# A change to a kernel

A Trainium2 kernel in raw Bass. Each change is traced through the code before it is run; then its result is given, and at the end why.

## The inputs

The reference program's inputs, by name, type and shape:

~~~text
x: float32 [2, 1024, 256]
ctx_1024: float32 [2, 77, 256]
fside_1x16xSxS2_0: float32 [1, 16, 1024, 77]
mask_Bx1x1xS2_ff0: float32 [2, 1, 1, 77]
L0_attn_Wq: float32 [256, 256]
L0_attn_Wk: float32 [256, 256]
L0_attn_Wv: float32 [256, 256]
L0_attn_Wff: float32 [256, 256]
L0_attn_bff: float32 [256]
L0_xattn_Wq: float32 [256, 1024]
L0_xattn_Wk: float32 [256, 1024]
L0_xattn_Wv: float32 [256, 1024]
L0_xattn_Wo: float32 [1024, 256]
L0_xattn_bo: float32 [256]
L0_ffn_ln_g: float32 [256]
L0_ffn_ln_b: float32 [256]
L0_ffn_attn_w: float32 [256, 256]
L0_ffn_attn_b: float32 [256]
L0_ffn_gate_w: float32 [256, 8]
L0_ffn_w1: float32 [8, 256, 1024]
L0_ffn_b1: float32 [8, 1024]
L0_ffn_w2: float32 [8, 1024, 256]
L0_ffn_b2: float32 [8, 256]
L0_ffn_next_w: float32 [256, 256]
L0_ffn_next_b: float32 [256]
L1_attn_adj_rows: int32 [32768]
L1_attn_adj_cols: int32 [32768]
L1_attn_adj_vals: float32 [32768]
L1_attn_wq: float32 [256, 64]
L1_attn_wk: float32 [256, 64]
L1_attn_wv_w: float32 [256, 256]
L1_attn_wv_b: float32 [256]
L1_attn_qkv_w: float32 [256, 1536]
L1_attn_out_w: float32 [512, 256]
L1_attn_out_b: float32 [256]
L1_attn_conv_w: float32 [8, 1, 33, 1]
L1_xattn_Wq: float32 [256, 1024]
L1_xattn_Wk: float32 [256, 1024]
L1_xattn_Wv: float32 [256, 1024]
L1_xattn_Wo: float32 [1024, 256]
L1_ffn_Wg: float32 [8, 256, 256]
L1_ffn_Wu: float32 [8, 256, 256]
L1_ffn_Wd: float32 [8, 256, 256]
L1_ffn_Wr: float32 [256, 8]
L1_ffn_temperature: float32 [1]
~~~

## The kernel

This version passes the check below. Parts that the changes do not touch are left out, as marked.

~~~python
from contextlib import ExitStack
import numpy as np
import concourse.bass as bass
from concourse import mybir
F32 = mybir.dt.float32
F32R = mybir.dt.float32r
BF16 = mybir.dt.bfloat16
I32 = mybir.dt.int32
ALU = mybir.AluOpType
ACT = mybir.ActivationFunctionType
AX = mybir.AxisListType.X
class Signal:
    def __init__(self, sem, raised=0):
        self.sem, self.raised, self.base, self.step = sem, raised, raised, 1
    def up(self):
        self.raised += self.step
        return self.sem, self.step
    def take(self, step):
        self.base, self.step = self.raised, step
# ... lines 20 to 24 left out
    def __init__(self, e, order):
        self.e, self.order, self.passed = e, order, {}
    def wait_ge(self, signal, n):
        self.wait_value(signal, signal.base + n * signal.step)
# ... lines 29 to 32 left out
    def step(self, ins, signal=None):
        signal = signal or self.order
        ins.then_inc(*signal.up())
        self.wait_ge(signal, signal.count)
# ... lines 37 to 40 left out
    def __init__(self, nc, ctx, A):
        self.nc, self.ctx, self.A = nc, ctx, A
        self.idle = [Signal(ctx.enter_context(nc.semaphore(f"s{i}"))) for i in range(150)]
        self.taken = []
        orders = [self.lasting() for _ in range(5)]
        self.pe, self.dve, self.act, self.pool, self.sp = [
            Engine(e, o) for e, o in zip((nc.tensor, nc.vector, nc.scalar, nc.gpsimd, nc.sync), orders)]
        self.orders = orders
        self.ends = []
    def lasting(self, step=1):
        return self.idle.pop(0).take(step)
    def semaphore_for(self, step=1):
# ... lines 53 to 55 left out
    def signals(self, n, step=1):
        return [self.semaphore_for(step) for _ in range(n)]
    def landing(self):
        return self.semaphore_for(16)
# ... lines 60 to 63 left out
    def behind(self, engine):
        for s, value in self.ends:
            engine.wait_value(s, value)
# ... lines 67 to 73 left out
    def sb(self, c, name, shape, dt=F32):
        return c.enter_context(self.nc.sbuf_tensor(name, shape, dt))
def mm(pe, o, l, r, first=True, last=True):
    return pe.e.matmul(o, l, r, start=first, stop=last, skip_group_check=True)
def tt(v, o, a, b, op):
    return v.e.tensor_tensor(o, a, b, op)
def ts(v, o, a, s1, s2, op0, op1):
    if op1 is None:
        return v.e.tensor_scalar(o, a, s1, None, op0)
    return v.e.tensor_scalar(o, a, s1, s2, op0, op1)
def sst(v, o, a, s, b, op0, op1):
    return v.e.scalar_tensor_tensor(out=o, in0=a, scalar=s, in1=b, op0=op0, op1=op1)
def red(v, o, i, op):
    return v.e.tensor_reduce(o, i, AX, op)
def raw(ap):
    return ap.bitcast(F32) if ap.dtype == F32R else ap
def dma(q, o, i):
    return q.e.dma_start(raw(o), raw(i))
def numbered(jobs):
    n, out = {}, {}
    for job in jobs:
        n[job[0]] = out[job] = n.get(job[0], 0) + 1
    return out
class Edges:
# ... lines 98 to 100 left out
    def __init__(self, K, c):
        self.K = K
        nc, sb = K.nc, K.sb
        self.adj = nc.dram_tensor("adj", [1024 * 1024 + 128, 1], F32, kind="Internal").ap()
        self.kdram = nc.dram_tensor("adj_key", [256, 128], F32, kind="Internal").ap()
        self.EE, self.IXE = K.EE, K.IXE
        self.KC = sb(c, "e_KC", [128, 256])
        self.VP = sb(c, "e_VP", [128, 256, 5], BF16)
        self.KR = sb(c, "e_KR", [128, 2, self.NB, 128])
        self.GP = sb(c, "e_GP", [128, 2])
        self.TH = sb(c, "e_TH", [128, 2])
        self.PL = sb(c, "e_PL", [128, 4])
        self.EQ = sb(c, "e_EQ", [128, self.RING, self.NB, 128], BF16)
        self.EP = sb(c, "e_EP", [128, 256, 5])
        self.EF = sb(c, "e_EF", [128, 64])
        self.EA = sb(c, "e_EA", [128, 64])
        self.own = sb(c, "e_own", [128, 1])
        self.zt = sb(c, "e_zt", [128, 256])
        with ExitStack() as early:
            self.ER = sb(early, "e_ER", [128, 2, 128], I32)
            self.EC = sb(early, "e_EC", [128, 2, 128], I32)
            self.EV = sb(early, "e_EV", [128, 2, 128])
            self.EH = sb(early, "e_EH", [128, 2, 128])
            self.EL = sb(early, "e_EL", [128, 2, 128])
            self.EG = sb(early, "e_EG", [128, 2, 128])
        self.edges_in = K.lasting(16)
        self.key_dve, self.key_out, self.turn_pe = K.lasting(), K.lasting(16), K.lasting()
        self.kc_dve, self.vp_dve, self.consts = K.lasting(), K.lasting(), K.lasting()
        self.place_dve, self.power_act = K.lasting(), K.lasting()
        self.keys_in = [K.lasting(16) for _ in range(2)]
        self.equal_pool, self.sum_pe, self.part_act = [K.lasting() for _ in range(3)]
        self.ready_dve, self.zero_pool, self.zero_out = K.lasting(), K.lasting(), K.lasting(16)
        self.added = [K.lasting(16) for _ in range(2)]
        self.sent = 0
# ... lines 135 to 158 left out
        ins = ts(v, self.PL[:, 2:3], self.PL[:, 0:1], 64.0, None, ALU.is_lt, None)
# ... lines 160 to 164 left out
        ins = ts(v, self.PL[:, 2:3], self.PL[:, 2:3], 2.0 ** 100, None, ALU.mult, None)
# ... lines 166 to 183 left out
        ins = ts(v, self.GP[:, 1:2], self.PL[:, 0:1], -log4, 95 * log4, ALU.mult, ALU.add)
# ... lines 185 to 189 left out
    def edges_sp(self, sp):
        A = self.K.A
# ... lines 192 to 248 left out
        for _ in range(n):
# ... lines 250 to 264 left out
def norm_dve(K, v, k, src, dst, var_dve, sd_act, done):
    st = K.stt[:, k % 4, :]
# ... lines 267 to 271 left out
def norm_act(K, s, k, n, var_dve, sd_act):
    st = K.stt[:, k % 4, :]
    s.wait_ge(var_dve, n)
    s.e.activation(st[:, 9:10], st[:, 7:8], ACT.Sqrt, bias=K.epsc[:, 0:1]).then_inc(*sd_act.up())
def stats_dve(K, v, var_dve, sd_act, before):
    SA = K.SA
    for i in range(16):
        before(i)
        ins = v.e.bn_stats(SA[:, i, 0:6], K.X[:, i, :])
    v.step(ins)
    for i in range(16):
        ins = v.e.bn_aggr(SA[:, i, 6:8], SA[:, i, 0:6])
    ins.then_inc(*var_dve.up())
    v.wait_ge(sd_act, var_dve.count)
    v.step(v.e.reciprocal(SA[:, :, 8], SA[:, :, 9]))
def stats_act(K, s, n, var_dve, sd_act):
    s.wait_ge(var_dve, n)
    s.e.activation(K.SA[:, :, 9], K.SA[:, :, 7], ACT.Sqrt, bias=K.epsc[:, 0:1]).then_inc(*sd_act.up())
def standard(K, v, i, dst):
    return v.e.tensor_scalar(dst, K.X[:, i, :], K.SA[:, i, 6:7], K.SA[:, i, 8:9], ALU.subtract, ALU.mult)
def stage_a(K, block):
    A, X, XT, ident, bank = K.A, K.X, K.XT, K.ident, K.bank
    pe, v, s, g, sp = K.pe, K.dve, K.act, K.pool, K.sp
    c = ExitStack()
    sb = K.sb
    NP = 7
    PB = [sb(c, f"a_P{i}", [128, 2, 512]) for i in range(NP)]
# ... lines 299 to 302 left out
    QS = [sb(c, f"a_QS{i}", [128, 2, 1024], F32R) for i in range(3)]
    KS = [sb(c, f"a_KS{i}", [128, 2, 1024], F32R) for i in range(3)]
    HL = K.HL
# ... lines 306 to 308 left out
    WL = [PB[NP - 2 + i][:, 0, :].rearrange("p (k n) -> p k n", k=2) for i in range(2)]
    WP = [sb(c, f"a_{n}", [128, 2, 256]) for n in ("WQ", "WK")]
    WV = sb(c, "a_WV", [128, 2, 256])
# ... lines 312 to 330 left out
    cx_in, ct_pe, ct_act = K.landing(), K.semaphore_for(), K.semaphore_for()
    ou_act, sel_pe, rb_dve, rq_dve, out_pe, out_dve, var_dve, sd_act, norm_done, xn_pe, xn_act = K.signals(11)
# ... lines 333 to 335 left out
    def schedule():
# ... lines 337 to 369 left out
        for i in range(16):
            at(1, i, "bias", i)
        for i in range(8):
            at(8, (9 + 2 * i if i < 4 else 9 + 3 * i), "out", 0, i)
            at(10, 2 * i + 2, "norm", i)
            at(10, 2 * i + 4, "turn", i)
        at(10, 0, "root", 0)
        step = 4
# ... lines 378 to 381 left out
        yield "m", 0
        for j in range(10):
            yield "s", 1, j
            yield from between.get(16 + j, ())
# ... lines 386 to 399 stand in the diff
                    yield "pv", u - 1, 7
# ... lines 401 to 408 stand in the diff
                        yield "spread", u - 1
                    if n == 7:
                        yield "recip", u - 1
                    if n == 11:
                        yield "scale", u - 1
# ... lines 414 to 425 left out
        yield "scale", 15
# ... lines 427 to 429 left out
        for i in range(4, 8):
            yield "out", 1, i
            yield "norm", 4 + i
            yield "turn", 4 + i
        yield "root", 2
        for i in range(12, 16):
            yield "norm", i
            yield "turn", i
    jobs = list(schedule())
    nth = numbered(jobs)
    place, couples, singles = {("edges",): 7}, 0, 0
    for job in jobs:
        if job[0] in ("s", "out") or job[:3] == ("prep", 0, 0) or job == ("scale", 15):
            place[job] = 2 * (couples % 2)
            couples += 1
        elif job[0] in ("st", "xt", "prep", "prep_v", "turn", "ctx", "m") or job[0] == "sums":
# ... lines 446 to 448 left out
    for job in jobs:
# ... lines 450 to 456 left out
    def tensor(_):
# ... lines 458 to 461 left out
        for job in jobs:
# ... lines 463 to 471 left out
            elif kind == "prep":
                b, gi, half, which = a
                W = WP[which]
# ... lines 475 to 479 left out
                mm(pe, bank(bk), W[:, 1, gi * 128:gi * 128 + 128], XT[:, 1, src], False, True).then_inc(*prep_pe.up())
# ... lines 481 to 575 left out
    def vector(_):
# ... lines 577 to 586 left out
        for job in jobs:
            kind, *a = job
            bk = place.get(job)
            if kind == "prep":
                b, gi, half, which = a
                H, L = HL[2 * which], HL[2 * which + 1]
                cols = slice(half * 512, half * 512 + 512)
# ... lines 594 to 623 left out
            elif kind == "scale" and a[0] == 15:
# ... lines 625 to 627 left out
                for h in range(2):
                    cols = slice(256 * h, 256 * h + 256)
# ... lines 630 to 651 left out
    def stack(q, k, part):
# ... lines 653 to 657 left out
        S, parts = ((QS, (0, 1, 0)), (KS, (2, 2, 3)))[part % 2]
# ... lines 659 to 661 left out
    def scalar(_):
        s.wait_ge(eps_pool, 1)
        for job in jobs:
# ... lines 665 to 674 left out
            elif kind == "prep":
                b, gi, half, which = a
                cols = slice(half * 512, half * 512 + 512)
# ... lines 678 to 732 left out
        g.step(g.e.affine_select(out=ident[:, :], in_=ident[:, :], compare_op=ALU.not_equal, fill=1.0, base=0,
                                 pattern=[[-1, 128]], channel_multiplier=1), ident_pool)
# ... lines 735 to 741 left out
        g.step(g.e.affine_select(out=sel[:, :].rearrange("p (a b) -> p a b", a=4),
                                 in_=sel[:, :].rearrange("p (a b) -> p a b", a=4),
                                 compare_op=ALU.not_equal, fill=1.0, base=-16, pattern=[[-32, 4], [0, 32]],
                                 channel_multiplier=1), sel_pool)
        for job in jobs:
# ... lines 747 to 773 left out
        def load(n, W, landed):
            dma(sp, W, A[n].rearrange("(c p) n -> p c n", p=128)).then_inc(*landed.up())
# ... lines 776 to 784 left out
        for job in jobs:
# ... lines 786 to 842 left out
    def __init__(self, K, WQ, WK, WV=None, WO=None):
        self.WQ, self.WK, self.WV, self.WO = WQ, WK, WV, WO
        self.wq_in, self.wk_in, self.wv_in, self.wo_in = [K.lasting(16) for _ in range(4)]
    def load(self, sp, A, which, name):
        if which in "qk":
            W, landed = (self.WQ, self.wq_in) if which == "q" else (self.WK, self.wk_in)
            for k in range(2):
                dma(sp, W[k], A[name][128 * k:128 * k + 128, :]).then_inc(*landed.up())
        else:
            W, landed = (self.WV, self.wv_in) if which == "v" else (self.WO, self.wo_in)
            dma(sp, W, A[name].rearrange("(c p) n -> p c n", p=128)).then_inc(*landed.up())
def stage_ctx(K, block, pre, scale, W, first):
    A, X, XT, CT, bank = K.A, K.X, K.XT, K.CT, K.bank
    pe, v, s, g, sp = K.pe, K.dve, K.act, K.pool, K.sp
    E = K.edges
    c = ExitStack()
    sb = K.sb
# ... lines 860 to 878 left out
    st = sb(c, pre + "st", [128, 2, 3, 16])
# ... lines 880 to 883 left out
    kp_pe, kp_dve, vp_pe, vp_act, wt_pe, wt_dve, wt_act, m_pe, m_dve, m_act = K.signals(10)
    u_pe, u_dve, u_act, s_pe, sub_dve, max_dve, exp_act, p_dve, turn_pe, turn_act = K.signals(10)
    wo_pe, y_dve, yb_dve, bm_pool, xt_pe, xt_act, var_dve, sd_act = K.signals(8)
# ... lines 887 to 891 left out
    def schedule():
        if not first:
            for q in range(3):
                yield "vt", q
            for q in range(4):
                yield "u", 0, q
        for q in range(3):
            yield "k", q
        for q in range(4):
            yield "wt", q
        for k in range(2):
            for q in range(3):
                yield "m", k, q
        for i in range(16 + lag):
            if i < 16:
                yield "scores", i
            if i == 0 and first:
                for q in range(3):
                    yield "vt", q
                for q in range(4):
                    yield "u", 0, q
            if 1 <= i < 17:
                yield "turn", i - 1
            if i < 16:
                yield "exp", i
                yield "soft", i
            if i < 2:
                yield "u", 1, 2 * i
                yield "u", 1, 2 * i + 1
            if 2 <= i < 18:
                yield "out", i - 2
                if not first and i % 4 == 1:
                    yield "norm", (i - 2) // 4
            if i >= lag:
                yield "xt", i - lag
    jobs = list(schedule())
    nth = numbered(jobs)
    place, n = {}, 0
    for job in jobs:
        if job[0] in ("k", "wt", "vt"):
# ... lines 932 to 947 left out
        for job in jobs:
# ... lines 949 to 1054 left out
        for job in jobs:
# ... lines 1056 to 1134 left out
    def scalar(_):
        K.behind(s)
        for job in jobs:
# ... lines 1138 to 1149 left out
            elif kind == "m":
                k, q = a
                s.wait_ge(m_pe, nth[job])
                s.e.copy(*moved(k, q, 1, bk)).then_inc(*m_act.up())
            elif kind == "u":
# ... lines 1155 to 1157 left out
                s.e.copy(*united(nth[job] - 1, 1, bk)).then_inc(*u_act.up())
            elif kind == "exp":
                i, = a
                ss = SS[i % 2]
                if first:
                    s.wait_ge(sub_dve, 3 * (i + 1))
                    s.e.activation(ss[:, :, :], ss[:, :, :], ACT.Exp, scale=scale).then_inc(*exp_act.up())
# ... lines 1165 to 1170 left out
            elif kind == "turn":
# ... lines 1172 to 1179 left out
                s.e.copy(PT[:, i % 2, 8, :], bank(5)[:, 0:128]).then_inc(*turn_act.up())
                s.e.copy(PT[0:80, i % 2, 9, :], bank(5)[0:80, 128:256]).then_inc(*turn_act.up())
            elif kind == "xt":
                i, = a
                s.wait_ge(xt_pe, i + 1)
                s.e.copy(XT[:, :, i * 128:i * 128 + 128], halves(bank(7)[:, 0:256])).then_inc(*xt_act.up())
            elif kind == "norm":
                q, = a
                four = slice(4 * (q % 2), 4 * (q % 2) + 4)
                s.wait_ge(var_dve, q + 1)
                s.e.activation(st8[:, four, 9], st8[:, four, 7], ACT.Sqrt, bias=K.epsc[:, 0:1]).then_inc(*sd_act.up())
    def gpsimd(_):
        K.behind(g)
        for job in jobs:
# ... lines 1194 to 1196 left out
            elif kind == "scores" and not first:
# ... lines 1198 to 1202 left out
                g.step(tt(g, BM[i % 2][:, :, :], FB[:, i % 8, :, :], MB[:, i // 8, :].unsqueeze(1).broadcast_to([128, 16, 77]),
                   ALU.add), bm_pool)
    def sync(_):
        def bias(*tiles):
            for i in tiles:
                dma(sp, FB[:, i, :, :], A["fside_1x16xSxS2_0"][0, :, 128 * i:128 * i + 128, :].rearrange(
                    "h q s -> q h s")).then_inc(*bias_in[i].up())
        K.behind(sp)
        if first:
            dma(sp, K.ZB[:, :], A["L0_xattn_bo"].rearrange("(o d) -> o d", o=1).broadcast_to([128, 256])).then_inc(*bo_in.up())
            W.load(sp, A, "v", "L0_xattn_Wv")
            W.load(sp, A, "o", "L0_xattn_Wo")
        else:
            dma(sp, MB[:, :, :], A["mask_Bx1x1xS2_ff0"].rearrange("b o u s -> (o u) b s").broadcast_to(
                [128, 2, 77])).then_inc(*mask_in.up())
            bias(0, 1)
        for job in jobs:
            kind, *a = job
            if kind == "u":
# ... lines 1222 to 1225 left out
                    UU[:, q, :, :]).then_inc(*u_out[q].up())
                if q == 3:
                    for landed in u_out:
                        sp.wait_ge(landed, b + 1)
                    dma(sp, UO[:, b, 0:9, :], udram[b, 0:1152, :].rearrange("(c p) d -> p c d", p=128)).then_inc(*u_in[b].up())
# ... lines 1231 to 1236 stand in the diff
    A, X, XT, ident, bank = K.A, K.X, K.XT, K.ident, K.bank
    pe, v, s, g, sp = K.pe, K.dve, K.act, K.pool, K.sp
    E = K.edges
    c = ExitStack()
    sb = K.sb
    NP = 5
# ... lines 1243 to 1250 left out
    PB = [sb(c, f"c_P{i}", [128, 2, 512]) for i in range(NP)]
# ... lines 1252 to 1269 left out
    st_pe, st_act, pv_pe, acc_dve, acc_pool, sum_pe, sr_act, rq_dve, rb_dve, ou_act, ot_pool = K.signals(11)
    xv_pe, xv_act, v_pe, v_act, v_dve = K.signals(5)
    wo_pe, wo_dve, var_dve, sd_act, norm_done, xt_pe, xt_act = K.signals(7)
    W = 32
    def direct(w):
        return w % 16 == 15
    def schedule():
# ... lines 1277 to 1280 left out
        for b in range(2):
# ... lines 1282 to 1301 left out
            for w in range(16 * b, 16 * b + 16):
                first = w == 16 * b
# ... lines 1304 to 1364 left out
    jobs = list(schedule())
# ... lines 1366 to 1370 left out
    def tensor(_):
# ... lines 1372 to 1376 left out
        for job in jobs:
# ... lines 1378 to 1414 left out
            elif kind == "st":
# ... lines 1416 to 1418 left out
                cols = slice(kt * 128, kt * 128 + 128)
# ... lines 1420 to 1487 left out
    def vector(_):
        K.behind(v)
        for job in jobs:
            kind, *a = job
            if kind == "prep_k":
                P, half = a
                cols = slice(half * 512, half * 512 + 512)
# ... lines 1495 to 1561 left out
        for job in jobs:
# ... lines 1563 to 1625 left out
        for job in jobs:
# ... lines 1627 to 1648 left out
        def load(name, W, landed):
            dma(sp, W, A[name].rearrange("(c p) n -> p c n", p=128)).then_inc(*landed.up())
        for job in jobs:
# ... lines 1652 to 1686 left out
def row(K, name, n=256):
    return K.A[name].rearrange("(o d) -> o d", o=1).broadcast_to([128, n])
def stage_f(K, block):
    A, X, XT, bank = K.A, K.X, K.XT, K.bank
    pe, v, s, g, sp = K.pe, K.dve, K.act, K.pool, K.sp
    c = ExitStack()
    sb = K.sb
# ... lines 1694 to 1700 left out
    HT = [sb(c, f"f_HT{i}", [128, 8, 256]) for i in range(2)]
# ... lines 1702 to 1704 left out
    CC = sb(c, "f_CC", [128, 84])
# ... lines 1706 to 1708 left out
    cc_pe, cc_dve, var_dve, sd_act, n_dve, nt_pe, nt_act = K.signals(7)
    a_pe, a_dve, at_dve, gt_pe, gt_act = K.signals(5)
    h_pe, h_act, y_pe, y_dve, o_pe, o_dve, gelu_act, sum_dve = K.signals(8)
    x_dve, xt_pe, xt_act, xl_dve = K.signals(4)
# ... lines 1713 to 1868 left out
        def load(name, W, landed):
            dma(sp, W, A[name].rearrange("(c p) n -> p c n", p=128)).then_inc(*landed.up())
# ... lines 1871 to 1889 left out
    def __init__(self, K, c):
        sb = K.sb
        self.WA = sb(c, "d_WA", [128, 2, 1536])
        self.WOUT = sb(c, "d_WOUT", [128, 4, 256])
        self.WVW = sb(c, "d_WVW", [128, 2, 256])
        self.WQK = sb(c, "d_WQK", [128, 2, 128])
        self.TT = sb(c, "d_TT", [128, 8, 160])
        self.VBB = sb(c, "d_VBB", [128, 256])
        self.OBB = sb(c, "d_OBB", [128, 256])
        self.XL = sb(c, "d_XL", [128, 2, 128])
        self.K = K
    def load(self, sp, A, landed):
        for name, W in (("L1_attn_qkv_w", self.WA[:, :, :]), ("L1_attn_wv_w", self.WVW[:, :, :]),
                        ("L1_attn_out_w", self.WOUT[:, :, :]), ("L1_attn_wq", self.WQK[:, :, 0:64]),
                        ("L1_attn_wk", self.WQK[:, :, 64:128])):
            dma(sp, W, A[name].rearrange("(c p) n -> p c n", p=128)).then_inc(*landed.up())
        dma(sp, self.TT[:, :, :], A["conv_toeplitz"]).then_inc(*landed.up())
        dma(sp, self.VBB[:, :], row(self.K, "L1_attn_wv_b")).then_inc(*landed.up())
        dma(sp, self.OBB[:, :], row(self.K, "L1_attn_out_b")).then_inc(*landed.up())
def stage_d(K, block, W1, tiles):
    A, X, XT, bank = K.A, K.X, K.XT, K.bank
    pe, v, s, g, sp = K.pe, K.dve, K.act, K.pool, K.sp
# ... lines 1912 to 1916 left out
    sb = K.sb
# ... lines 1918 to 1938 left out
    WQ, WK, WV, WO = tiles
# ... lines 1940 to 1946 left out
    wt_pe, wt_act, wt_dve, l_pe, l_act, lb_dve, fill_pool, i4_dve, bo_pool = K.signals(9)
    a2_pe, a2s_dve, a2e_act, a2_dve, col_pe, rm_dve, rmt_pe, inv_dve, sc_pe, sc_dve, at_pe, at_dve, z0_dve = K.signals(13)
    xz_pe, xzT_pe, xzT_act, t7_dve, p15_pe, t15_dve, p13_pe, t13_dve, z_pe, zT_pe, z_dve, zT_act = K.signals(12)
# ... lines 1950 to 2005 left out
        for it in range(6):
# ... lines 2007 to 2034 left out
    jobs = list(schedule())
    nth = numbered(jobs)
    place, n = {}, 4
    for job in jobs:
        if job[0] in ("wt", "v", "m", "b", "s3", "t3", "w3", "s1", "t1", "o"):
# ... lines 2040 to 2042 left out
        elif job[0] in ("e", "et", "qk", "adj"):
# ... lines 2044 to 2060 left out
        for job in jobs:
# ... lines 2062 to 2279 left out
        for job in jobs:
# ... lines 2281 to 2418 left out
    def scalar(_):
        K.behind(s)
        for job in jobs:
# ... lines 2422 to 2427 left out
            elif kind == "l":
                w, = a
                s.wait_ge(l_pe, w + 1)
                s.e.activation(LL[w][:, :, :], bank(w).rearrange("p (a n) -> p a n", a=4), ACT.Copy,
                               scale=1.0 / 16 if w else 1.0 / 128).then_inc(*l_act.up())
# ... lines 2433 to 2520 left out
def stage_gate(K, block, EN, VB, al):
    X, XT, SA, bank = K.X, K.XT, K.SA, K.bank
    pe, v, s, g, sp = K.pe, K.dve, K.act, K.pool, K.sp
    c = ExitStack()
    SG = K.sb(c, "d_SG", [128, 4, 256])
    NM = K.sb(c, "d_NM", [128, 8])
    sig_act, sq_act, dif_dve, mul_dve, mul_pool, mix_dve, var_dve, sd_act, rs_dve = K.signals(9)
    x_act, x_dve, xt_pe, xt_act, xt_dve = K.signals(5)
    def mixed(engine, i):
        engine.wait_ge(mul_pool if i % 2 else mul_dve, i // 2 + 1)
    def tensor(_):
        K.behind(pe)
        for i in range(16):
            if i < 8:
                pe.wait_ge(x_act, i + 1)
            else:
                pe.wait_ge(x_dve, i - 7)
# ... lines 2538 to 2541 left out
    def vector(_):
        K.behind(v)
        def roots(k):
            tiles = slice(8 * k, 8 * k + 8)
            v.wait_ge(sd_act, k + 1)
# ... lines 2547 to 2549 left out
        for n in range(19):
            if n < 16:
                sst(v, EN[:, n, :], VB[:, n, :], al[:, 0, n % 8:n % 8 + 1], EN[:, n, :], ALU.mult,
                    ALU.subtract).then_inc(*dif_dve.up())
# ... lines 2554 to 2558 left out
            if 2 <= n < 18:
                i = n - 2
                mixed(v, i)
                sst(v, X[:, i, :], EN[:, i, :], 2.0, X[:, i, :], ALU.mult, ALU.add).then_inc(*mix_dve.up())
            if n > 2:
# ... lines 2564 to 2567 left out
                if i % 8 == 7:
                    ins.then_inc(*var_dve.up())
            if n == 12:
                roots(0)
                sst(v, NM[:, :], SA[:, 0:8, 6], -1.0, SA[:, 0:8, 8], ALU.mult, ALU.mult).then_inc(*rs_dve.up())
        roots(1)
        for i in range(8, 16):
            standard(K, v, i, X[:, i, :]).then_inc(*x_dve.up())
            if i > 9 and i % 2:
                t = i - 2
                v.wait_ge(xt_pe, t + 1)
                v.e.tensor_copy(XT[:, :, t * 128:t * 128 + 128], halves(bank(2 + t % 4)[:, 0:256])).then_inc(*xt_dve.up())
        v.wait_ge(xt_pe, 16)
        v.e.tensor_copy(XT[:, :, 15 * 128:16 * 128], halves(bank(2 + 15 % 4)[:, 0:256])).then_inc(*xt_dve.up())
    def scalar(_):
        K.behind(s)
        for i in range(16):
# ... lines 2585 to 2587 left out
            s.e.activation(sg, VB[:, i, :], ACT.Sigmoid, scale=al[:, 1, i % 8:i % 8 + 1]).then_inc(*sig_act.up())
            s.wait_ge(sig_act, i + 1)
            s.e.activation(sg, sg, ACT.Square).then_inc(*sq_act.up())
        for k in range(2):
            tiles = slice(8 * k, 8 * k + 8)
            s.wait_ge(var_dve, k + 1)
            s.e.activation(SA[:, tiles, 9], SA[:, tiles, 7], ACT.Sqrt, bias=K.epsc[:, 0:1]).then_inc(*sd_act.up())
            if k == 0:
                s.wait_ge(rs_dve, 1)
                for i in range(8):
                    s.e.activation(X[:, i, :], X[:, i, :], ACT.Identity, bias=NM[:, i:i + 1],
                                   scale=SA[:, i, 8:9]).then_inc(*x_act.up())
# ... lines 2600 to 2604 left out
    def turned(i):
        s.wait_ge(xt_pe, i + 1)
        s.e.copy(XT[:, :, i * 128:i * 128 + 128], halves(bank(2 + i % 4)[:, 0:256])).then_inc(*xt_act.up())
    def gpsimd(_):
        K.behind(g)
        for i in range(1, 16, 2):
            g.wait_ge(sq_act, i + 1)
            g.wait_ge(dif_dve, i + 1)
            g.step(tt(g, EN[:, i, :], EN[:, i, :], SG[:, i % 4, :], ALU.mult), mul_pool)
    def sync(_):
# ... lines 2615 to 2712 stand in the diff
        summed = v.mark(red(v, rs[:, 0, :], r3("w"), ALU.add))
# ... lines 2714 to 2725 stand in the diff
        v.step(ts(v, rs[:, 0, :], rs[:, 0, :], 1e-8, None, ALU.is_lt, None))
        pick = rs[:, 0, :].unsqueeze(2).broadcast_to([128, 16, 8])
        tt(v, r3("fb"), r3("fb"), pick, ALU.mult)
        v.step(tt(v, r3("z"), r3("w"), pick, ALU.mult))
# ... lines 2730 to 2781 stand in the diff
        g.step(g.e.affine_select(out=LT[:, :, :], in_=LT[:, :, :], compare_op=ALU.is_ge, fill=1.0, base=0, pattern=[[-1, 8], [1, 8]],
# ... lines 2783 to 2798 stand in the diff
    K.run(block, tensor, vector, scalar, gpsimd, sync)
    c.close()
def build(nc, A, out):
    with ExitStack() as ctx:
        K = Kernel(nc, ctx, A)
        PS = ctx.enter_context(nc.psum_tensor("PS", [128, 4096], F32))
        K.bank = lambda i, n=1: PS[:, 512 * i:512 * (i + n)]
        K.X = K.sb(ctx, "X", [128, 16, 256])
        K.XT = K.sb(ctx, "XT", [128, 2, 2048])
        K.ident = K.sb(ctx, "ident", [128, 128])
        K.epsc = K.sb(ctx, "epsc", [128, 1])
        K.onesf = K.sb(ctx, "onesf", [128, 128])
        K.ZB = K.sb(ctx, "ZB", [128, 256])
        K.stt = K.sb(ctx, "stt", [128, 4, 16])
        K.LS = K.sb(ctx, "LS", [128, 4, 256])
        K.SA = K.sb(ctx, "SA", [128, 16, 10])
        K.CT = K.sb(ctx, "CT", [128, 2, 154])
        K.EE = K.sb(ctx, "e_EE", [128, 256])
        K.IXE = K.sb(ctx, "e_IX", [128, 256], I32)
        parts = ExitStack()
        K.HL = [K.sb(parts, f"a_{n}", [128, 1024], F32R) for n in ("QH", "QL", "KH", "KL")]
        QH, QL, KH, KL = [t[:, :].bitcast(F32) for t in K.HL]
        K.W0 = Weights(K, (QH, QL), (KH, KL))
        ectx = ExitStack()
        K.edges = Edges(K, ectx)
        with nc.Block() as block:
            stage_a(K, block)
            ectx.close()
            K.W0.WV = K.sb(parts, "b_WV", [128, 2, 1024])[:, :, :]
            K.W0.WO = K.sb(parts, "b_WO", [128, 8, 256])[:, :, :]
            stage_ctx(K, block, "b_", 0.125, K.W0, True)
            stage_c(K, block)
            parts.close()
            last = ExitStack()
# ... lines 2833 to 2846 stand in the diff
    import concourse.bacc as _bacc
    from concourse.bass_utils import run_bass_kernel_spmd as _run
    nc = _bacc.Bacc("TRN2", target_bir_lowering=False, num_devices=1)
    arrays, A = {}, {}
    for name in inputs:
        if name in _UNUSED:
            continue
        if name == "L1_attn_conv_w":
# ... lines 2855 to 2860 left out
            A["conv_toeplitz"] = nc.dram_tensor("in_conv", a.shape, F32, kind="ExternalInput").ap()
# ... lines 2862 to 2870 left out
        A[key] = nc.dram_tensor(f"in_{key}", a.shape, mybir.dt.from_np(a.dtype), kind="ExternalInput").ap()
# ... lines 2872 to 2875 left out
~~~

## The check

Each version is built for the chip and then run in the instruction-level simulator with its race detector on. The run must end, and the outputs must be finite and agree with the reference within bounds. A version can fail by a data race, a semaphore race, a deadlock, NaN or inf, wrong values, a read of memory that it has not written, or a refusal by the build. The simulator fills memory that was never written with NaN and refuses most reads of bytes that still belong to an earlier tile.

## Change 1, to the kernel above

~~~diff
--- before.py
+++ after.py
@@ -386,14 +386,13 @@
         for u in range(16):
             for n in range(16):
                 yield "st", u, n, 0
-                if n % 2 == 0:
-                    yield "st", u, n, 1
                 if n < 6 and u + 1 < 16:
                     yield "s", u + 1, n + 10
                 if n >= 6 and u + 2 < 16:
                     yield "s", u + 2, n - 6
                 if n == 5 and u + 1 < 16:
                     yield "row", u + 1
+                yield "st", u, n, 1
                 if n == 8 and u + 1 < 16:
                     yield "m", u + 1
                 if n == 1 and u:
@@ -401,8 +400,6 @@
                     yield "turn_ou", u - 1
                 if n > 1 and n % 2:
                     yield "pv", u, n // 2 - 1
-                if n % 2:
-                    yield "st", u, n, 1
                 yield from late.get((u, n), ())
                 if u:
                     if n == 3:
@@ -1231,6 +1228,12 @@
                     dma(sp, UO[0:80, b, 9, :], udram[b, 1152:1232, :]).then_inc(*u_in[b].up())
                     if not first:
                         bias(*((4, 5, 6, 7) if b else (2, 3)))
+        if not first:
+            sp.wait_ge(wt_pe, 4)
+            sp.wait_ge(kp_pe, 3)
+            K.experts.load_router(sp, A)
+            for e in range(2):
+                K.experts.load(sp, A, e)
     K.run(block, tensor, vector, scalar, gpsimd, sync)
     c.close()
 def stage_c(K, block):
@@ -2615,98 +2618,119 @@
         K.behind(sp)
     K.run(block, tensor, vector, scalar, gpsimd, sync)
     c.close()
+class Experts:
+    def __init__(self, K, tiles):
+        WQ, WK, WV, WO = [t[:, :, :].rearrange("p a n -> p (a n)") for t in tiles]
+        self.raw = [t[:, 0:1536].rearrange("p (w k n) -> p w k n", w=3, k=2) for t in (WQ, WK)]
+        self.WR = WQ[:, 1536:1552].rearrange("p (k n) -> p k n", k=2)
+        self.TE = WQ[:, 1552:1554]
+        self.SL = WV[:, 0:1024].rearrange("p (i n) -> p i n", i=2)
+        self.PR = [t.rearrange("p (i n) -> p i n", i=2) for t in (WV[:, 1024:2048], WO[:, 0:1024])]
+        self.R8 = WO[:, 1024:2048].rearrange("p (a b c) -> p a b c", a=16, b=8)
+        self.w_in = [K.lasting(16) for _ in range(2)]
+        self.wr_in = K.lasting(16)
+    def load(self, sp, A, e):
+        for w, n in enumerate(("L1_ffn_Wg", "L1_ffn_Wu", "L1_ffn_Wd")):
+            dma(sp, self.raw[e % 2][:, w, :, :], A[n][e].rearrange("(c p) n -> p c n", p=128)).then_inc(*self.w_in[e % 2].up())
+    def load_router(self, sp, A):
+        dma(sp, self.WR, A["L1_ffn_Wr"].rearrange("(c p) n -> p c n", p=128)).then_inc(*self.wr_in.up())
+        dma(sp, self.TE[:, 0:1],
+            A["L1_ffn_temperature"].rearrange("(o d) -> o d", o=1).broadcast_to([128, 1])).then_inc(*self.wr_in.up())
 def stage_h(K, block, out):
-    A, X, XT, bank = K.A, K.X, K.XT, K.bank
+    A, X, XT, SA, bank = K.A, K.X, K.XT, K.SA, K.bank
     pe, v, s, g, sp = K.pe, K.dve, K.act, K.pool, K.sp
+    Q = K.experts
     c = ExitStack()
     sb = K.sb
-    WG = [sb(c, f"h_WG{i}", [128, 2, 256]) for i in range(2)]
-    WU = [sb(c, f"h_WU{i}", [128, 2, 256]) for i in range(2)]
-    WD = [sb(c, f"h_WD{i}", [128, 2, 256]) for i in range(2)]
-    XH = sb(c, "h_XH", [128, 2, 2048], F32R)
-    XLo = sb(c, "h_XL", [128, 2, 2048], F32R)
-    WH = [sb(c, f"h_WH{i}", [128, 2, 2, 256], F32R) for i in range(2)]
-    WL = [sb(c, f"h_WL{i}", [128, 2, 2, 256], F32R) for i in range(2)]
-    WR = sb(c, "h_WR", [128, 2, 8])
-    TE = sb(c, "h_TE", [128, 2])
+    WH = sb(c, "h_WH", [128, 8, 3, 2, 256], F32R)
+    WL = sb(c, "h_WL", [128, 8, 3, 2, 256], F32R)
+    XH = [sb(c, f"h_XH{i}", [128, 2, 512], F32R) for i in range(2)]
+    XLo = [sb(c, f"h_XL{i}", [128, 2, 512], F32R) for i in range(2)]
+    HH = [sb(c, f"h_HH{i}", [128, 2, 512], F32R) for i in range(2)]
+    HL = [sb(c, f"h_HL{i}", [128, 2, 512], F32R) for i in range(2)]
     R = {n: sb(c, "h_" + n, [128, 16, 8]) for n in ("inh", "dist", "w", "fb", "z", "rank")}
-    R8 = [sb(c, f"h_R8{i}", [128, 16, 8, 8]) for i in range(2)]
+    R8 = [Q.R8, K.LS[:, :, :].rearrange("p a (b c d) -> p (a b) c d", b=4, c=8)]
     LT = sb(c, "h_LT", [128, 8, 8])
     rs = sb(c, "h_rs", [128, 2, 16])
-    SL = sb(c, "h_SL", [128, 2, 512])
-    HT = [sb(c, f"h_HT{i}", [128, 2, 512]) for i in range(2)]
-    wr_in, te_in, out_in = [K.landing() for _ in range(3)]
-    w_in = [K.landing() for _ in range(2)]
+    NM = sb(c, "h_NM", [128, 4])
+    SL, PR, TE, WR = Q.SL, Q.PR, Q.TE, Q.WR
+    out_in = K.landing()
     wh_act, wl_dve, xh_act, xl_dve, lt_pool, r_pe, z_dve, inh_act = K.signals(8)
     cen_dve, abs_act, w_act, fb_act, route_dve = K.signals(5)
-    up_pe, silu_act, ht_dve, down_pe, acc_dve, var_dve, sd_act, x_dve = K.signals(8)
+    up_pe, silu_act, pr_dve, hh_act, hl_dve, down_pe, acc_dve = K.signals(7)
+    var_dve, sd_act, nm_dve, x_dve, x_act = K.signals(5)
     CENTER, LOWER, UPPER = float(np.exp(-1.0)), float(0.5 - np.log(4.0 / 3.0)), 0.5
-    jobs = [(e, tb) for e in range(8) for tb in range(4)]
+    def schedule():
+        yield "split_w", 0, 0
+        yield "split_x", 0
+        yield "split_w", 0, 1
+        yield "route",
+        for n in range(33):
+            tb, e = divmod(n, 8)
+            if n < 32:
+                yield "up", n
+                if n == 0:
+                    yield "split_w", 0, 2
+                if n == 1:
+                    yield "weigh",
+            if n:
+                yield "down", n - 1
+            if n < 7:
+                for w in range(3):
+                    yield "split_w", n + 1, w
+            if e == 5 and tb < 3:
+                yield "split_x", tb + 1
+            if n == 26:
+                yield "norm", 0
+        yield "norm", 1
+    jobs = list(schedule())
+    split = {job: n for n, job in enumerate([job for job in jobs if job[0] == "split_w"], 1)}
     def r3(n):
         return R[n][:, :, :]
     def tensor(_):
         K.behind(pe)
-        pe.wait_ge(wr_in, 1)
-        for i in range(16):
-            for k in range(2):
-                ins = mm(pe, bank(7)[:, 8 * i:8 * i + 8], XT[:, k, 128 * i:128 * i + 128], WR[:, k, :], k == 0, k == 1)
-        ins.then_inc(*r_pe.up())
-        for n in range(33):
-            if n < 32:
-                e, tb = jobs[n]
+        for job in jobs:
+            kind, *a = job
+            if kind == "route":
+                pe.wait_ge(Q.wr_in, 2)
+                for i in range(16):
+                    for k in range(2):
+                        ins = mm(pe, bank(7)[:, 8 * i:8 * i + 8], XT[:, k, 128 * i:128 * i + 128], WR[:, k, :], k == 0, k == 1)
+                ins.then_inc(*r_pe.up())
+            elif kind == "up":
+                n, = a
+                tb, e = divmod(n, 8)
                 for i in range(2):
                     for w in range(2):
                         bk = w + 2 * i
-                        pe.wait_ge(wl_dve, 2 * (e + 1))
+                        pe.wait_ge(wl_dve, split["split_w", e, w])
                         pe.wait_ge(xl_dve, tb + 1)
                         if n:
-                            pe.wait_ge(ht_dve if w else silu_act, 2 * n - 1 + i)
+                            pe.wait_ge(pr_dve if w else silu_act, 2 * n - 1 + i)
                         parts = [(W, x, k) for k in range(2) for W, x in ((WH, XH), (WL, XH), (WH, XLo))]
                         for q, (W, x, k) in enumerate(parts):
-                            ins = mm(pe, bank(bk), W[e % 2][:, w, k, 128 * i:128 * i + 128], x[:, k, 512 * tb:512 * tb + 512],
-                                     q == 0, q == 5)
+                            ins = mm(pe, bank(bk), W[:, e, w, k, 128 * i:128 * i + 128], x[tb % 2][:, k, :], q == 0, q == 5)
                         ins.then_inc(*up_pe.up())
-            if n:
-                e, tb = jobs[n - 1]
+            elif kind == "down":
+                n, = a
+                tb, e = divmod(n, 8)
+                pe.wait_ge(wl_dve, split["split_w", e, 2])
+                pe.wait_ge(hl_dve, 2 * (n + 1))
                 for i in range(4):
-                    pe.wait_ge(ht_dve, 2 * n)
-                    if n > 1:
-                        pe.wait_ge(acc_dve, 4 * (n - 2) + i + 1)
+                    if n:
+                        pe.wait_ge(acc_dve, 4 * (n - 1) + i + 1)
                     elif i == 3:
                         pe.wait_ge(z_dve, 1)
-                    for k in range(2):
-                        ins = mm(pe, bank(4 + i)[:, 0:256], HT[(n - 1) % 2][:, k, 128 * i:128 * i + 128], WD[e % 2][:, k, :],
-                                 k == 0, k == 1)
+                    parts = [(h, W, k) for k in range(2) for h, W in ((HH, WH), (HH, WL), (HL, WH))]
+                    for q, (h, W, k) in enumerate(parts):
+                        ins = mm(pe, bank(4 + i)[:, 0:256], h[n % 2][:, k, 128 * i:128 * i + 128], W[:, e, 2, k, :], q == 0, q == 5)
                     ins.then_inc(*down_pe.up())
-    def split_dve(e):
-        for i, W in ((0, WG), (1, WU)):
-            v.wait_ge(wh_act, 2 * e + i + 1)
-            tt(v, WL[e % 2][:, i, :, :], W[e % 2][:, :, :], WH[e % 2][:, i, :, :].bitcast(F32), ALU.subtract).then_inc(*wl_dve.up())
-    def split_act(e):
-        for i, W in ((0, WG), (1, WU)):
-            s.wait_ge(w_in[e % 2], 3 * (e // 2 + 1))
-            if e > 1:
-                s.wait_ge(up_pe, 16 * (e - 1))
-            s.e.copy(WH[e % 2][:, i, :, :], W[e % 2][:, :, :]).then_inc(*wh_act.up())
     def share(n, k):
         v.step(red(v, rs[:, k, :], r3(n), ALU.add))
         v.step(ts(v, rs[:, k, :], rs[:, k, :], 1e-8, None, ALU.max, None))
         v.step(v.e.reciprocal(rs[:, k, :], rs[:, k, :]))
         return tt(v, r3(n), r3(n), rs[:, k, :].unsqueeze(2).broadcast_to([128, 16, 8]), ALU.mult)
-    def vector(_):
-        K.behind(v)
-        split_dve(0)
-        for tb in range(4):
-            cols = slice(512 * tb, 512 * tb + 512)
-            v.wait_ge(xh_act, tb + 1)
-            tt(v, XLo[:, :, cols], XT[:, :, cols], XH[:, :, cols].bitcast(F32), ALU.subtract).then_inc(*xl_dve.up())
-        v.wait_ge(te_in, 1)
-        v.step(v.e.reciprocal(TE[:, 1:2], TE[:, 0:1]))
-        v.wait_ge(r_pe, 1)
-        ts(v, r3("z"), bank(7)[:, 0:128].rearrange("p (a n) -> p a n", n=8), TE[:, 1:2], None, ALU.mult,
-           None).then_inc(*z_dve.up())
-        v.wait_ge(inh_act, 1)
-        ts(v, r3("dist"), r3("inh"), CENTER, None, ALU.subtract, None).then_inc(*cen_dve.up())
+    def weigh_dve():
         v.wait_ge(w_act, 1)
         v.step(sst(v, r3("w"), r3("inh"), LOWER, r3("w"), ALU.is_ge, ALU.mult))
         v.step(sst(v, r3("w"), r3("inh"), UPPER, r3("w"), ALU.is_le, ALU.mult))
@@ -2714,12 +2738,12 @@
         a = R["fb"][:, :, :].unsqueeze(2).broadcast_to([128, 16, 8, 8])
         b_ = R["fb"][:, :, :].unsqueeze(3).broadcast_to([128, 16, 8, 8])
         v.wait_ge(fb_act, 1)
-        tt(v, R8[0][:, :, :, :], a, b_, ALU.is_gt)
-        v.step(tt(v, R8[1][:, :, :, :], a, b_, ALU.is_equal))
+        tt(v, R8[0], a, b_, ALU.is_gt)
+        v.step(tt(v, R8[1], a, b_, ALU.is_equal))
         v.wait_ge(lt_pool, 1)
-        v.step(tt(v, R8[1][:, :, :, :], R8[1][:, :, :, :], LT[:, :, :].unsqueeze(1).broadcast_to([128, 16, 8, 8]), ALU.mult))
-        v.step(tt(v, R8[0][:, :, :, :], R8[0][:, :, :, :], R8[1][:, :, :, :], ALU.add))
-        v.step(red(v, r3("rank"), R8[0][:, :, :, :], ALU.add))
+        v.step(tt(v, R8[1], R8[1], LT[:, :, :].unsqueeze(1).broadcast_to([128, 16, 8, 8]), ALU.mult))
+        v.step(tt(v, R8[0], R8[0], R8[1], ALU.add))
+        v.step(red(v, r3("rank"), R8[0], ALU.add))
         v.step(sst(v, r3("fb"), r3("rank"), 2.0, r3("fb"), ALU.is_lt, ALU.mult))
         v.step(share("fb", 1))
         v.wait_ge(v.order, summed)
@@ -2730,52 +2754,116 @@
         v.step(tt(v, r3("w"), r3("w"), r3("z"), ALU.subtract))
         v.step(tt(v, r3("w"), r3("w"), r3("fb"), ALU.add))
         share("w", 0).then_inc(*route_dve.up())
-        for n in range(33):
-            if n < 32:
+    def tiles_of(k):
+        return range(12, 16) if k else range(12)
+    def vector(_):
+        K.behind(v)
+        for job in jobs:
+            kind, *a = job
+            if kind == "split_w":
+                e, w = a
+                v.wait_ge(wh_act, split[job])
+                tt(v, WL[:, e, w, :, :], Q.raw[e % 2][:, w, :, :], WH[:, e, w, :, :].bitcast(F32),
+                   ALU.subtract).then_inc(*wl_dve.up())
+            elif kind == "split_x":
+                tb, = a
+                v.wait_ge(xh_act, tb + 1)
+                tt(v, XLo[tb % 2][:, :, :], XT[:, :, 512 * tb:512 * tb + 512], XH[tb % 2][:, :, :].bitcast(F32),
+                   ALU.subtract).then_inc(*xl_dve.up())
+            elif kind == "route":
+                v.wait_ge(Q.wr_in, 2)
+                v.step(v.e.reciprocal(TE[:, 1:2], TE[:, 0:1]))
+                v.wait_ge(r_pe, 1)
+                ts(v, r3("z"), bank(7)[:, 0:128].rearrange("p (a n) -> p a n", n=8), TE[:, 1:2], None, ALU.mult,
+                   None).then_inc(*z_dve.up())
+                v.wait_ge(inh_act, 1)
+                ts(v, r3("dist"), r3("inh"), CENTER, None, ALU.subtract, None).then_inc(*cen_dve.up())
+            elif kind == "weigh":
+                weigh_dve()
+            elif kind == "up":
+                n, = a
                 for i in range(2):
                     v.wait_ge(silu_act, 2 * n + i + 1)
                     v.wait_ge(up_pe, 4 * n + 2 * i + 2)
                     if n > 1:
-                        v.wait_ge(down_pe, 4 * (n - 1))
-                    tt(v, HT[n % 2][:, i, :], bank(1 + 2 * i), SL[:, i, :], ALU.mult).then_inc(*ht_dve.up())
-            if n % 4 == 1 and n // 4 + 1 < 8:
-                split_dve(n // 4 + 1)
-            if n:
-                e, tb = jobs[n - 1]
+                        v.wait_ge(hh_act, 2 * (n - 1))
+                    tt(v, PR[n % 2][:, i, :], bank(1 + 2 * i), SL[:, i, :], ALU.mult).then_inc(*pr_dve.up())
+                for i in range(2):
+                    v.wait_ge(hh_act, 2 * n + i + 1)
+                    tt(v, HL[n % 2][:, i, :], PR[n % 2][:, i, :], HH[n % 2][:, i, :].bitcast(F32),
+                       ALU.subtract).then_inc(*hl_dve.up())
+            elif kind == "down":
+                n, = a
+                tb, e = divmod(n, 8)
                 v.wait_ge(route_dve, 1)
                 for i in range(4):
                     t = 4 * tb + i
-                    v.wait_ge(down_pe, 4 * (n - 1) + i + 1)
-                    if n > 4:
-                        v.wait_ge(acc_dve, 4 * (n - 5) + i + 1)
+                    v.wait_ge(down_pe, 4 * n + i + 1)
+                    if e:
+                        v.wait_ge(acc_dve, 4 * (n - 1) + i + 1)
                     sst(v, X[:, t, :], bank(4 + i)[:, 0:256], R["w"][:, t, e:e + 1], X[:, t, :], ALU.mult,
                         ALU.add).then_inc(*acc_dve.up())
-        v.wait_ge(acc_dve, 128)
-        stats_dve(K, v, var_dve, sd_act, lambda i: None)
-        for i in range(16):
-            standard(K, v, i, X[:, i, :]).then_inc(*x_dve.up())
+            elif kind == "norm":
+                k, = a
+                tiles = tiles_of(k)
+                for i in tiles:
+                    v.wait_ge(acc_dve, 128 if k else 96)
+                    ins = v.e.bn_stats(SA[:, i, 0:6], X[:, i, :])
+                v.step(ins)
+                for i in tiles:
+                    ins = v.e.bn_aggr(SA[:, i, 6:8], SA[:, i, 0:6])
+                ins.then_inc(*var_dve.up())
+                v.wait_ge(sd_act, k + 1)
+                v.step(v.e.reciprocal(SA[:, tiles.start:tiles.stop, 8], SA[:, tiles.start:tiles.stop, 9]))
+                if k:
+                    sst(v, NM[:, :], SA[:, 12:16, 6], -1.0, SA[:, 12:16, 8], ALU.mult, ALU.mult).then_inc(*nm_dve.up())
+                for i in tiles:
+                    if not k or i % 2 == 0:
+                        standard(K, v, i, X[:, i, :]).then_inc(*x_dve.up())
     def scalar(_):
         K.behind(s)
-        split_act(0)
-        for tb in range(4):
-            cols = slice(512 * tb, 512 * tb + 512)
-            s.e.copy(XH[:, :, cols], XT[:, :, cols]).then_inc(*xh_act.up())
-        s.wait_ge(z_dve, 1)
-        s.e.activation(r3("inh"), r3("z"), ACT.Sigmoid).then_inc(*inh_act.up())
-        s.wait_ge(cen_dve, 1)
-        s.e.activation(r3("dist"), r3("dist"), ACT.Abs).then_inc(*abs_act.up())
-        s.wait_ge(abs_act, 1)
-        s.e.activation(r3("w"), r3("dist"), ACT.Exp, scale=-1.0 / 0.1).then_inc(*w_act.up())
-        s.e.activation(r3("fb"), r3("dist"), ACT.Exp, scale=-1.0 / 0.3).then_inc(*fb_act.up())
-        for n in range(32):
-            for i in range(2):
-                s.wait_ge(up_pe, 4 * n + 2 * i + 1)
-                if n:
-                    s.wait_ge(ht_dve, 2 * (n - 1) + i + 1)
-                s.e.activation(SL[:, i, :], bank(2 * i), ACT.Silu).then_inc(*silu_act.up())
-            if n % 4 == 1 and n // 4 + 1 < 8:
-                split_act(n // 4 + 1)
-        stats_act(K, s, 1, var_dve, sd_act)
+        for job in jobs:
+            kind, *a = job
+            if kind == "split_w":
+                e, w = a
+                s.wait_ge(Q.w_in[e % 2], 3 * (e // 2 + 1))
+                s.e.copy(WH[:, e, w, :, :], Q.raw[e % 2][:, w, :, :]).then_inc(*wh_act.up())
+            elif kind == "split_x":
+                tb, = a
+                if tb > 1:
+                    s.wait_ge(up_pe, 32 * (tb - 1))
+                s.e.copy(XH[tb % 2][:, :, :], XT[:, :, 512 * tb:512 * tb + 512]).then_inc(*xh_act.up())
+            elif kind == "route":
+                s.wait_ge(z_dve, 1)
+                s.e.activation(r3("inh"), r3("z"), ACT.Sigmoid).then_inc(*inh_act.up())
+                s.wait_ge(cen_dve, 1)
+                s.e.activation(r3("dist"), r3("dist"), ACT.Abs).then_inc(*abs_act.up())
+                s.wait_ge(abs_act, 1)
+                s.e.activation(r3("w"), r3("dist"), ACT.Exp, scale=-1.0 / 0.1).then_inc(*w_act.up())
+                s.e.activation(r3("fb"), r3("dist"), ACT.Exp, scale=-1.0 / 0.3).then_inc(*fb_act.up())
+            elif kind == "up":
+                n, = a
+                for i in range(2):
+                    s.wait_ge(up_pe, 4 * n + 2 * i + 1)
+                    if n:
+                        s.wait_ge(pr_dve, 2 * (n - 1) + i + 1)
+                    s.e.activation(SL[:, i, :], bank(2 * i), ACT.Silu).then_inc(*silu_act.up())
+                for i in range(2):
+                    s.wait_ge(pr_dve, 2 * n + i + 1)
+                    if n > 1:
+                        s.wait_ge(down_pe, 4 * (n - 1))
+                    s.e.copy(HH[n % 2][:, i, :], PR[n % 2][:, i, :]).then_inc(*hh_act.up())
+            elif kind == "norm":
+                k, = a
+                tiles = tiles_of(k)
+                s.wait_ge(var_dve, k + 1)
+                s.e.activation(SA[:, tiles.start:tiles.stop, 9], SA[:, tiles.start:tiles.stop, 7], ACT.Sqrt,
+                               bias=K.epsc[:, 0:1]).then_inc(*sd_act.up())
+                if k:
+                    s.wait_ge(nm_dve, 1)
+                    for i in (13, 15):
+                        s.e.activation(X[:, i, :], X[:, i, :], ACT.Identity, bias=NM[:, i - 12:i - 11],
+                                       scale=SA[:, i, 8:9]).then_inc(*x_act.up())
     def gpsimd(_):
         K.behind(g)
         g.step(g.e.memset(LT[:, :, :], 0.0))
@@ -2783,16 +2871,13 @@
                           channel_multiplier=0), lt_pool)
     def sync(_):
         K.behind(sp)
-        dma(sp, WR[:, :, :], A["L1_ffn_Wr"].rearrange("(c p) n -> p c n", p=128)).then_inc(*wr_in.up())
-        dma(sp, TE[:, 0:1], A["L1_ffn_temperature"].rearrange("(o d) -> o d", o=1).broadcast_to([128, 1])).then_inc(*te_in.up())
-        for e in range(8):
-            if e > 1:
-                sp.wait_ge(down_pe, 16 * (e - 1))
-                sp.wait_ge(wl_dve, 2 * (e - 1))
-            for n, W in (("L1_ffn_Wg", WG), ("L1_ffn_Wu", WU), ("L1_ffn_Wd", WD)):
-                dma(sp, W[e % 2][:, :, :], A[n][e].rearrange("(c p) n -> p c n", p=128)).then_inc(*w_in[e % 2].up())
+        for e in range(2, 8):
+            sp.wait_ge(wl_dve, split["split_w", e - 2, 2])
+            Q.load(sp, A, e)
         for i in range(4):
-            sp.wait_ge(x_dve, 4 * (i + 1))
+            sp.wait_ge(x_dve, 4 * (i + 1) if i < 3 else 14)
+            if i == 3:
+                sp.wait_ge(x_act, 2)
             dma(sp, out.rearrange("b (t p) d -> p (b t) d", p=128)[:, 4 * i:4 * i + 4, :],
                 X[:, 4 * i:4 * i + 4, :]).then_inc(*out_in.up())
         sp.wait_ge(out_in, 4)
@@ -2833,14 +2918,15 @@
             WQ, WK, WV = [K.sb(last, "g_" + n, [128, 2, 1024]) for n in ("WQ", "WK", "WV")]
             WO = K.sb(last, "g_WO", [128, 8, 256])
             W1 = Weights(K, (WQ[:, 0, :], WQ[:, 1, :]), (WK[:, 0, :], WK[:, 1, :]), WV[:, :, :], WO[:, :, :])
+            K.experts = Experts(K, (WQ, WK, WV, WO))
             ahead = ExitStack()
             K.ahead = Ahead(K, ahead)
             stage_f(K, block)
             stage_d(K, block, W1, (WQ, WK, WV, WO))
             ahead.close()
             stage_ctx(K, block, "g_", 1.0, W1, False)
+            stage_h(K, block, out)
             last.close()
-            stage_h(K, block, out)
 _T = {"L0_attn_Wq": "L0_attn_WqT", "L0_attn_Wk": "L0_attn_WkT", "L0_attn_Wv": "L0_attn_WvT", "L0_attn_Wff": "L0_attn_WffT"}
 _UNUSED = ("L0_ffn_gate_w",)
 def kernel(**inputs):
~~~

### Trace

**1. Diff by hunk.**
- Stage_a schedule: `"st", u, n, 1` now always follows the `s`/`row` yields. It was directly after `st u,n,0` for even n, and after `pv` for odd n.
- Stage_ctx `sync`: SP waits on `wt_pe` and `kp_pe`, then loads the router and experts 0 and 1 when `not first`.
- `Experts`: views over g_WQ, g_WK, g_WV and g_WO, plus three lasting semaphores.
- Stage_h: order changes to `tb, e = divmod(n, 8)`. It has resident WH/WL, double-buffered XH/XLo/HH/HL, a split down product, and the norm in two parts.
- Build: `Experts` is created and `last.close()` moves after stage_h.

**2. Space, in bytes per partition.** Lasting tensors: X 16384, XT 16384, ident 512, epsc 4, onesf 512, ZB 1024, stt 256, LS 4096, SA 640, CT 1232, EE and IX 2048, giving 43092. The four g_ tiles add 32768, giving 75860. WH and WL are 8·3·2·256·4 = 49152 each, giving 174164. Eight tiles of 4096 (XH, XLo, HH, HL) give 206932. R is 6·512 = 3072, LT 256, rs 128, NM 16, for 210404. The Trainium skill puts usable space at about 208 KiB, 212992. About 2.5 KiB remains, enough for small padding.

**3. Views.** `raw` takes elements 0:1536 of WQ and WK (3·2·256). WR takes 1536:1552 and TE 1552:1554. SL is WV 0:1024, PR is WV 1024:2048 and WO 0:1024, R8[0] is WO 1024:2048. None overlap. R8[1] merges LS a (step 256) with b (step 64, count 4), and 4·64 = 256, so the merge is legal and gives 16×8×8.

**4. Early loads.** Do they overwrite attention weights still being read? The schedule has four `wt` jobs and three `k` jobs, and SP holds at `sp.wait_ge(wt_pe, 4)` and `sp.wait_ge(kp_pe, 3)`. The PE bodies and increments of those jobs are left out; the counts equal one raise per job, as `m_pe` with `nth[job]` does. SL, PR and R8 live in WV/WO and are written only in stage_h after `K.behind`. On the printed lines this holds.

**5. Expert load semaphores.** w_in[0] receives three DMAs for e=0. ACT waits `3 * (e // 2 + 1)` = 3, the full total, so no partial landing can meet it. Expert 2 is issued after `wl_dve >= split[0,2]` = 3. DVE raised that after waiting `wh_act >= 3`, so both readers of raw[0] are done, and no later wait for 3 on w_in[0] remains open. For e=7, SP waits split[5,2] = 18, then w_in[1] reaches 12 = 3·(7//2+1). `wr_in` has two DMAs and both consumers wait for 2.

**6. Up matmuls.** Trip n=0: split 1 and 2 and xl 1 are raised before `route`. Trip n=1 needs splits 4 and 5, yielded after up 0, and silu/pr values 1 and 2, matching n=0. At n=31, pr waits are 61 and 62, exactly n=30's values. Experts have separate WH/WL slots, so weights need no reuse wait. ACT and DVE follow the same job order, so no wait points past a job that depends on it.

**7. X buffers.** `split_x` 1, 2, 3 fall at n = 5, 13, 21. XH[0] is rewritten for tb=2 after `up_pe >= 32`, which is all of tb 0 (8·4). tb=3 waits 64. DVE writes XLo only after xh_act, so it inherits that wait. PE waits `xl_dve >= tb+1`.

**8. PR, HH, HL.** ACT rewrites HH[n%2] after `down_pe >= 4(n-1)`, the end of down n-2. DVE writes HL after hh_act `2n+i+1`, so this also protects HL. PR[n%2] is rewritten after hh_act `2(n-1)`, covering ACT's read at n-2. Does DVE's own HL read of PR at n-2 have an order? Down n-2 waited for hl_dve 2(n-1), up n follows it on PE, and the PR write waits for up_pe of n. HL reading PR on DVE is a same-engine read after write; it waits for hh_act, which ACT raised after pr_dve. SL is rewritten after pr_dve 2(n-1)+i+1.

**9. Banks.** Down n writes bank 4+i after `acc_dve` 4(n-1)+i+1. At n=0 only bank 7 had a reader, closed by z_dve 1. Up uses banks 0..3, with silu and product waits. No engine pair shares a bank unordered.

**10. Accumulation into X.** For e>0 the wait is on 4(n-1)+i+1, the same tile one expert earlier. For e=0 the tile is untouched in this stage. Expert order per tile stays 0..7. `down` waits route_dve, and weigh comes before down 0 in the list. The moved weigh needs w_act and fb_act, raised in ACT's route before up 0. Operand pairs are F32R tiles produced by copy or tensor_tensor and read back bitcast, the form of the old split.

**11. Norm.** norm 0 sits at n=26 after down 25: 104 raises issued, 96 needed for tiles 0..11. ACT reaches norm 0 after up 26, whose product and down_pe 100 precede it; no cycle. Later downs touch tiles 12..15 only. norm 1 waits 128 = 32·4. DVE raises x_dve 12, then 14 with tiles 12 and 14; ACT does 13 and 15 with x_act 2. Output waits are 4, 8, 12, then 14 and 2. NM is −mean·rstd, columns 1 and 3 for tiles 13 and 15. ACT reads them after nm_dve, which also follows the stepped reciprocal and bn_stats reads.

**12. Stage_a order.** Is a bank or exp slot now waited for too early? `nth` counts by kind, and the order among `st` jobs is unchanged: u,n,0 then u,n,1. `place` is recomputed from the list, and all engines walk it. At n=3, `pv u,0` concerns earlier tiles, whose st jobs are already issued in either order. If ACT holds for that pv, PE can reach it unless the st itself waits on that bank. The bank predecessor lines and the probability slot waits are left out, so this is the least proven place.

**13. Semaphores.** Three more lasting ones from 150: orders 5, Edges 19, two Weights 8, Experts 3 make 35 visible. Stage_d shows 34 local in its printed lists. Totals with hidden lines cannot be formed, but no shortage shows.

**14. Weighing.** No fault follows from printed lines. The riskiest new access is the expert DMA into g_WQ/g_WK during stage_ctx, closed by the waits on `wt_pe` 4 and `kp_pe` 3. The reordered stage_a st jobs come next, with a deadlock or race as the possible failure. The forecast is that the version should pass.

Verdict before the run: it passes the check (chance of passing: 77 in 100).

### Result

The version passed the check. It also gave the right result on a Trainium2 chip.

## Why change 1 passed

A near version failed with a semaphore race:

~~~text
SemaphoreRace: Activation (I-26077) waits for semaphore $151 s51 >= 17, which can be met by SP (I-23242) (incremented it to 17) and also by SP (I-23244) (incremented it to 49): on hardware the wait may pass after either.
~~~

From that version to this one:

~~~diff
--- before.py
+++ after.py
@@ -2827,5 +2827,5 @@
             if kind == "split_w":
                 e, w = a
-                s.wait_ge(Q.w_in[e % 2], 3 * (e // 2) + w + 1)
+                s.wait_ge(Q.w_in[e % 2], 3 * (e // 2 + 1))
                 s.e.copy(WH[:, e, w, :, :], Q.raw[e % 2][:, w, :, :]).then_inc(*wh_act.up())
             elif kind == "split_x":
~~~

The easiest place to break is the arrival of expert weights. `Experts.load` issues three DMAs that all raise `self.w_in[e % 2]`, and no wait separates them. The Trainium skill's DMA page says that each of up to 16 engines adds 1 as its own share lands, and that two DMAs in flight on one semaphore can fill each other's count. Only the full total therefore proves that one given matrix has landed.

The line `s.wait_ge(Q.w_in[e % 2], 3 * (e // 2 + 1))` asks for that total. `sp.wait_ge(wl_dve, split["split_w", e - 2, 2])` holds the next three DMAs back until both readers of the staging buffer have finished, so nothing later can meet the wait.

The near version waited for `3 * (e // 2) + w + 1`. Its message fits w = 0 of a first load: 17 is one increment of 16 above an apparent base of 1, and 49 is three. That base is inferred, because the lines that recycle semaphores are left out. The message says that either SP increment may satisfy the wait, so ACT could have copied a matrix still in flight. Expert 0 or expert 1 is likely; the message does not name which. Stale weights on a chip from that version: not run.

The trace in hindsight. The forecast was right. Step 5 decided it: it gave the wait as 3, "the full total", and found the next load gated by `wl_dve`. Recounted, split[0,2] is 3, split[5,2] is 18, and `w_in[1]` ends at 12.

The space sum recounts to 210404 bytes, and `norm` 0 has 104 raises before it, with 96 needed.

Step 4 rested on left-out PE bodies and step 12 on left-out bank and slot waits. Step 13 could not form the semaphore total. The pass settles all three for the checker. The right result on the chip agrees, but does not by itself prove each unseen order.

To carry over. When a change makes several DMAs in flight share one semaphore, check that every wait asks for the total of the whole batch, and that the next batch is issued only after the consumers have passed that wait or, as far as the semaphore alone is concerned, after the whole batch has landed.
